# Reordering phase A of the decoder kernel: the router-side transpose of the normalised rows and its copies run earlier in the step on the Tensor and Scalar engines, and one normalisation runs earlier on the Vector engine

A Trainium2 kernel in raw Bass, reviewed for correctness before it was run.

## The reference

~~~python
import numpy as np
import jax
import jax.numpy as jnp
def _softmax(x, axis=-1):
    return jax.nn.softmax(x, axis=axis)
def _gelu(x):
    return jax.nn.gelu(x, approximate=True)
def _silu(x):
    return jax.nn.silu(x)
def _sigmoid(x):
    return jax.nn.sigmoid(x)
def _layernorm(x, axis=-1, eps=1e-05):
    m = jnp.mean(x, axis=axis, keepdims=True)
    v = jnp.var(x, axis=axis, keepdims=True)
    return (x - m) / jnp.sqrt(v + eps)
def _scatter_add(tgt, idx, src, axis=0):
    return tgt.at[idx].add(src)
def _segment_sum(src, seg, n):
    return jax.ops.segment_sum(src, seg, n)
kernel_name = 'mk_decoder_preln_d1_seqx_r8_b0f0e4'
def setup_inputs(seed: int=0):
    np.random.seed(seed)
    _w = jnp.asarray
    def _rec_inputs():
        import jax
        import jax.numpy as jnp
        _rk = jax.random.key(seed)
        x = 7.22e-05 + 1 * jax.random.normal(jax.random.fold_in(_rk, 1), (64, 64, 128), jnp.float32)
        _lenS = 64 - jax.random.randint(jax.random.fold_in(_rk, 7), (64,), 0, max(1, 64 // 4) + 1, jnp.int32)
        _lenS2 = 64 - jax.random.randint(jax.random.fold_in(_rk, 8), (64,), 0, max(1, 64 // 4) + 1, jnp.int32)
        _ctx_1024P = jax.random.normal(jax.random.fold_in(_rk, 11), (64, 16, 128), jnp.float32)
        _ctx_1024c = jax.random.dirichlet(jax.random.fold_in(_rk, 511), 0.3 * jnp.ones((16,), jnp.float32), (64, 64))
        _ctx_1024t = jnp.einsum('bsk,bkd->bsd', _ctx_1024c, _ctx_1024P)
        _ctx_1024t = _ctx_1024t * jax.lax.rsqrt(jnp.mean(jnp.square(_ctx_1024t)) + 1e-12) * 0.953939
        ctx_1024 = 4.13588e-05 + 0.999923 * (_ctx_1024t + 0.3 * jax.random.normal(jax.random.fold_in(_rk, 611), (64, 64, 128), jnp.float32))
        return (x, ctx_1024)
    x, ctx_1024 = _rec_inputs()
    def _L0_attn_setup():
        import jax, jax.numpy as jnp
        import numpy as np
        import math
        B, S, D, H = (4, 256, 128, 16)
        DK = D // H
        key = jax.random.key(seed)
        ks = jax.random.split(key, 5)
        scale = 1.0 / math.sqrt(D)
        return {'x': jax.random.normal(ks[0], (B, S, D), dtype=jnp.float32), 'Wv': jax.random.normal(ks[1], (D, D), dtype=jnp.float32) * scale, 'bv': jax.random.normal(ks[2], (D,), dtype=jnp.float32) * scale, 'Wo': jax.random.normal(ks[3], (D, D), dtype=jnp.float32) * scale, 'bo': jax.random.normal(ks[4], (D,), dtype=jnp.float32) * scale}
    _L0_attn_all = _L0_attn_setup()
    _L0_attn_in = {k: v for k, v in _L0_attn_all.items() if k in ('Wv', 'bv', 'Wo', 'bo')}
    del _L0_attn_all
    def _L0_xattn_setup():
        import jax, jax.numpy as jnp
        import numpy as np
        NUM_UNITS = 128
        NUM_HEADS = 16
        key = jax.random.key(seed)
        kq, kk, kv = jax.random.split(key, 3)
        B, T, U = (4, 256, NUM_UNITS)
        return {'querys': jax.random.normal(kq, (B, T, U), dtype=jnp.float32), 'keys': jax.random.normal(kk, (B, T, U), dtype=jnp.float32), 'values': jax.random.normal(kv, (B, T, U), dtype=jnp.float32)}
    _L0_xattn_all = _L0_xattn_setup()
    _L0_xattn_in = {k: v for k, v in _L0_xattn_all.items() if k in ()}
    del _L0_xattn_all
    def _L0_ffn_setup():
        import jax, jax.numpy as jnp
        import numpy as np
        B, T, C, I, E = (4, 256, 128, 352, 7)
        def _swiglu(h, w1, w2, w3):
            return jax.nn.silu(h @ w1.T) * (h @ w3.T) @ w2.T
        key = jax.random.key(seed)
        ks = jax.random.split(key, 9)
        sc_c = 1.0 / np.sqrt(C)
        sc_i = 1.0 / np.sqrt(I)
        return {'x': jax.random.normal(ks[0], (B, T, C), jnp.float32), 'router_w': jax.random.normal(ks[1], (E, C), jnp.float32) * sc_c, 'routing_bias': jnp.zeros((E,), jnp.float32), 'sw1': jax.random.normal(ks[2], (I, C), jnp.float32) * sc_c, 'sw2': jax.random.normal(ks[3], (C, I), jnp.float32) * sc_i, 'sw3': jax.random.normal(ks[4], (I, C), jnp.float32) * sc_c, 'ew1': jax.random.normal(ks[5], (E, I, C), jnp.float32) * sc_c, 'ew2': jax.random.normal(ks[6], (E, C, I), jnp.float32) * sc_i, 'ew3': jax.random.normal(ks[7], (E, I, C), jnp.float32) * sc_c}
    _L0_ffn_all = _L0_ffn_setup()
    _L0_ffn_in = {k: v for k, v in _L0_ffn_all.items() if k in ('router_w', 'routing_bias', 'sw1', 'sw2', 'sw3', 'ew1', 'ew2', 'ew3')}
    del _L0_ffn_all
    return {'x': x, 'ctx_1024': ctx_1024, 'L0_attn_Wv': _L0_attn_in['Wv'], 'L0_attn_bv': _L0_attn_in['bv'], 'L0_attn_Wo': _L0_attn_in['Wo'], 'L0_attn_bo': _L0_attn_in['bo'], 'L0_ffn_router_w': _L0_ffn_in['router_w'], 'L0_ffn_routing_bias': _L0_ffn_in['routing_bias'], 'L0_ffn_sw1': _L0_ffn_in['sw1'], 'L0_ffn_sw2': _L0_ffn_in['sw2'], 'L0_ffn_sw3': _L0_ffn_in['sw3'], 'L0_ffn_ew1': _L0_ffn_in['ew1'], 'L0_ffn_ew2': _L0_ffn_in['ew2'], 'L0_ffn_ew3': _L0_ffn_in['ew3']}
def reference(x, ctx_1024, L0_attn_Wv, L0_attn_bv, L0_attn_Wo, L0_attn_bo, L0_ffn_router_w, L0_ffn_routing_bias, L0_ffn_sw1, L0_ffn_sw2, L0_ffn_sw3, L0_ffn_ew1, L0_ffn_ew2, L0_ffn_ew3):
    import jax
    import jax.numpy as jnp
    def _L0_attn_ref(x, Wv, bv, Wo, bo):
        import jax, jax.numpy as jnp
        import numpy as np
        import math
        B, S, D, H = (4, 256, 128, 16)
        DK = D // H
        b, s, d = x.shape
        h, dk = (H, DK)
        p = jnp.einsum('bsd,ed->bse', x, Wv) + bv
        p = p.reshape(b, s, h, dk).transpose(0, 2, 1, 3)
        q = k = v = p
        scores = jnp.einsum('bhqd,bhkd->bhqk', q, k) / math.sqrt(dk)
        attn = jax.nn.softmax(scores, axis=-1)
        out = jnp.einsum('bhqk,bhkd->bhqd', attn, v)
        out = out.reshape(b, s, h * dk)
        return jnp.einsum('bsd,ed->bse', out, Wo) + bo
    def _L0_xattn_ref(querys, keys, values):
        import jax, jax.numpy as jnp
        import numpy as np
        NUM_UNITS = 128
        NUM_HEADS = 16
        B, Tq, U = querys.shape
        Tk = keys.shape[1]
        H = NUM_HEADS
        D = U // H
        q = querys.reshape(B, Tq, H, D).transpose(2, 0, 1, 3)
        k = keys.reshape(B, Tk, H, D).transpose(2, 0, 1, 3)
        v = values.reshape(B, Tk, H, D).transpose(2, 0, 1, 3)
        scores = jnp.einsum('hbqd,hbkd->hbqk', q, k) / jnp.sqrt(jnp.float32(D))
        probs = jax.nn.softmax(scores, axis=3)
        out = jnp.einsum('hbqk,hbkd->hbqd', probs, v)
        return out.transpose(1, 2, 0, 3).reshape(B, Tq, H * D)
    def _L0_ffn_ref(x, router_w, routing_bias, sw1, sw2, sw3, ew1, ew2, ew3):
        import jax, jax.numpy as jnp
        import numpy as np
        B, T, C, I, E = (4, 256, 128, 352, 7)
        def _swiglu(h, w1, w2, w3):
            return jax.nn.silu(h @ w1.T) * (h @ w3.T) @ w2.T
        b, t, c = x.shape
        shared_out = _swiglu(x, sw1, sw2, sw3)
        logits = jnp.clip(x @ router_w.T + routing_bias, -50.0, 50.0)
        probs = jax.nn.sigmoid(logits)
        num_switched = 1
        topk_probs, topk_idx = jax.lax.top_k(probs, num_switched)
        topk_probs = jnp.clip(topk_probs, 1e-08, 1.0 - 1e-08)
        xf = x.reshape(-1, c)
        sel = topk_idx.reshape(-1)
        p = topk_probs.reshape(-1)
        switched = jnp.zeros_like(xf)
        n_experts = ew1.shape[0]
        for e in range(n_experts):
            y = _swiglu(xf, ew1[e], ew2[e], ew3[e])
            w = jnp.where(sel == e, p, 0.0)
            switched = switched + w[:, None] * y
        switched = switched.reshape(b, t, c)
        total_weight = 0.5 + topk_probs.sum(axis=-1)
        total_weight = jnp.clip(total_weight[..., None] + 1e-08, 0.5, 2.0)
        return 0.5 / total_weight * shared_out + switched / total_weight
    x = x + _L0_attn_ref(_layernorm(x, axis=-1), L0_attn_Wv, L0_attn_bv, L0_attn_Wo, L0_attn_bo)
    x = x + _L0_xattn_ref(_layernorm(x, axis=-1), ctx_1024, ctx_1024)
    x = x + _L0_ffn_ref(_layernorm(x, axis=-1), L0_ffn_router_w, L0_ffn_routing_bias, L0_ffn_sw1, L0_ffn_sw2, L0_ffn_sw3, L0_ffn_ew1, L0_ffn_ew2, L0_ffn_ew3)
    return x
_drawn_inputs = setup_inputs
def setup_inputs(seed=0):
    import zlib
    import numpy as np
    out = dict(_drawn_inputs(seed))
    spreads = {'L0_ffn_routing_bias': (0.0, 0.1)}
    factors = {}
    for name, (base, spread) in spreads.items():
        noise = np.random.default_rng([zlib.crc32(name.encode()), seed]).standard_normal(out[name].shape)
        drawn = base * np.exp(spread * noise) if base else spread * noise
        out[name] = jnp.asarray(drawn.astype(out[name].dtype))
    for name, factor in factors.items():
        out[name] = (out[name] * factor).astype(out[name].dtype)
    return out
~~~

## The kernel before

This version passed the check below.

Parts that the change does not touch are left out, as marked.

~~~python
from contextlib import ExitStack
import concourse.bass as bass
from concourse import mybir
P = 128
D = 128
S = 64
B = 64
H = 16
DK = D // H
NB = P // S
U = B // NB
G = 2
HG = H // G
HP = H // 2
E = 7
NE = E + 1
I = 352
NTOK = B * S
CH = 3
LAST = I - (CH - 1) * P
SLOTS = (NTOK + E * (P - 1)) // P
NROW = 4
ROW = 2 * D + 2
WT, TOK = 2 * D, 2 * D + 1
VW = 2 * NB * (DK + 1)
VALL = 384
NOWHERE = 1.0e6
EPS = 1e-5
KNEE = 8.0
Q_KNEE = 1.0 + 2.718281828459045 ** -KNEE
F32 = mybir.dt.float32
I32 = mybir.dt.int32
ALU = mybir.AluOpType
ACT = mybir.ActivationFunctionType
AX = mybir.AxisListType
def build(nc, x, ctxk, ctxv, wv, bv, wo, bo, rw, rb, wup, wdn, ident, hmask, tri, small, tokens, out):
    ctx = ExitStack()
    with ctx:
        def sb(name, shape, dt=F32):
            return ctx.enter_context(nc.sbuf_tensor(name, shape, dt))
        sems = {}
        def sem(name):
            if name not in sems:
                sems[name] = ctx.enter_context(nc.semaphore(name))
# ... lines 45 to 50 left out
        h_all = sb("h_all", [P, U, D])
        hT_all = sb("hT_all", [P, U, D])
        wup_sb = sb("wup_sb", [P, NE, 2 * I])
        wdn_sb = sb("wdn_sb", [P, NE, CH, D])
# ... lines 55 to 59 left out
        rb_sb = sb("rb_sb", [P, E])
        id_sb = sb("id_sb", [P, P])
        hmask_sb = sb("hmask_sb", [P, HG + 2])
        tri_sb = sb("tri_sb", [P, 2, P])
# ... lines 64 to 74 left out
        rs = {k: sb(f"rs_{k}", [P, 1]) for k in "psx"}
        xn = {k: sb(f"xn_{k}", [P, D]) for k in "psx"}
        xnT = sb("xnT", [P, D])
        pn = sb("pn", [P, D])
# ... lines 79 to 88 left out
        onT = sb("onT", [P, D])
        hT = sb("hT", [P, D])
        bank = [ctx.enter_context(nc.psum_tensor(f"bank{i}", [P, 512], F32)) for i in range(8)]
        ps_s = {"s": [bank[0], bank[1]], "x": [bank[2], bank[3]]}
        ps_o = {"s": bank[4], "x": bank[5]}
        ps_xT = ps_p = ps_pT = bank[6][:, 0:P]
        ps_r = bank[6][:, 512 - U * E:].rearrange("p (u e) -> p u e", e=E)
        ps_qT = ps_oT = ps_wo = ps_hT = bank[7][:, 0:P]
        rowb = [sb(f"rowb{i}", [P, ROW]) for i in range(NROW)]
        place = [sb(f"place{i}", [P, 1], I32) for i in range(NROW)]
# ... lines 99 to 128 left out
        DELAY = {"n": 0, "p": 1, "s": 2, "o": 3, "w": 4, "x": 5, "y": 6, "r": 7}
        A_STEPS, A_PEEL, A_LOOP_END = U + 7, 8, U
# ... lines 131 to 153 left out
        def early_unit(u):
            return isinstance(u, int) and u < 2
        def first_unit(u):
            return isinstance(u, int) and u < 1
        block = ctx.enter_context(nc.Block())
        o_dram = nc.dram_tensor("attention_out", (U, NB, H, S, DK), F32, kind="Internal").ap()
        o_rows = o_dram.rearrange("u b h q d -> (u b h q d)").rearrange("(u p c) -> u p c", p=P, c=D)
        hs_dram = nc.dram_tensor("sorted_rows", (SLOTS * P, ROW), F32, kind="Internal").ap()
        hs_tiles = hs_dram.rearrange("(s p) c -> p s c", p=P)
        @block.sync
        def _(sp):
            xv = x.rearrange("(u p) d -> p u d", p=P)
            load(sp, x_all[:, 0:2, :], xv[:, 0:2, :], "l_x0")
            load(sp, id_sb[:], ident, "l_first")
            load(sp, wv_sb[:], wv, "l_first")
            load(sp, bv_sb[:], bv.partition_broadcast(P), "l_first")
# ... lines 170 to 213 left out
        N_FIRST, N_SECOND, N_ROUTER = 16 * 5, 16 * 2, 16 * 4
# ... lines 215 to 220 left out
        def _(pool):
# ... lines 222 to 249 left out
            def body(u, par, live):
                if live("r"):
                    rstd("x", u["r"])
                if live("x"):
                    if first_unit(u["x"]):
                        pool.wait_ge(sem("l_ctx"), 32)
                    by_head("x", par["x"], ck_all[:, u["x"], :].rearrange("p (g k) -> p g k", g=G), u["x"])
# ... lines 257 to 267 left out
                if live("p"):
                    if first_unit(u["p"]):
                        pool.wait_ge(sem("l_first"), N_FIRST)
                    pool.wait_ge(sem("p_xn"), at(u["p"]))
# ... lines 272 to 274 left out
                if live("r"):
                    wait_apart(pool, ("x_xn", at(u["r"])))
                    nc.gpsimd.tensor_copy(h_all[:, u["r"], :], xn["x"][:]).then_inc(sem("x_h"), 1)
            phase_a(pool, body)
            pool.wait_ge(sem("prefilled"), 16 * (U + 1))
# ... lines 280 to 283 left out
                    in_=rowb[p][:, :], in_offset=None).then_inc(sem(f"b_sent{p}"), 16)
            steps(pool, send, U, 0, 0, turn=NROW)
            def put(s, p):
                wait_apart(pool, ("f_y", at(s + U)))
                pool.indirect_dma_start(
                    out=out, out_offset=bass.IndirectOffsetOnAxis(ap=token[p][:, 0:1], axis=0),
                    in_=yrow[p][:, :], in_offset=None,
                    bounds_check=NTOK - 1, oob_is_err=False).then_inc(sem(f"c_put{p}"), 16)
            steps(pool, put, SLOTS, 0, SLOTS % NROW, turn=NROW)
            for q in range(NROW):
                pool.wait_ge(sem(f"c_put{q}"), 16 * len(range(q, SLOTS, NROW)))
        @block.tensor
        def _(pe):
            pe.wait_ge(sem("l_first"), N_FIRST)
            pe.wait_ge(sem("zeros"), 1)
            pe.wait_ge(sem("v_ones"), 8)
            def scores(k, par, u, g):
                if g == 0:
                    pe.wait_ge(sem(f"{k}_khd"), at(u))
                    pe.wait_ge(sem(f"{k}_qbd"), at(u))
                if not first_unit(u):
                    pe.wait_ge(sem(f"{k}_prT{g}"), at(u) - 1)
                nc.tensor.matmul(ps_s[k][g][:, :], q_bd[k][par][:, g, :],
                                 k_hd[k][par][:, g, :, :].rearrange("p h k -> p (h k)"),
                                 start=True, stop=True).then_inc(sem(f"{k}_sc"), 1)
            def turn(k, u, g):
                pe.wait_ge(sem(f"{k}_exp{g}"), at(u))
                for i in range(4):
                    last = nc.tensor.transpose(ps_s[k][g][:, i * P:(i + 1) * P],
                                               pr[k][:, g, 2 * i:2 * i + 2, :].rearrange("p h k -> p (h k)"), id_sb[:])
                last.then_inc(sem(f"{k}_turn{g}"), 1)
            def weigh(k, par, u, g):
                pe.wait_ge(sem(f"{k}_prT{g}"), at(u))
                if g == 0:
                    pe.wait_ge(sem(f"{k}_v"), at(u))
                    if not first_unit(u):
                        pe.wait_ge(sem(f"{k}_on"), at(u) - 1)
                for i in range(4):
                    at_col = (4 * g + i) * VW
                    last = nc.tensor.matmul(ps_o[k][:, at_col:at_col + P], prT[k][:, g, i, :],
                                            v_bd[k][par][:, at_col:at_col + P], start=True, stop=True)
                last.then_inc(sem(f"{k}_pv"), 1)
            def reached(u, ahead):
                return min(at(u) + ahead, U) if isinstance(u, int) else at(u) + ahead
            def body(u, par, live):
                if live("p"):
                    pe.wait_ge(sem("p_xn"), at(u["p"]))
                    if not first_unit(u["p"]):
                        pe.wait_ge(sem("s_qbd"), at(u["p"]) - 1)
                    nc.tensor.transpose(ps_xT, xn["p"][:], id_sb[:]).then_inc(sem("p_xT"), 1)
                if live("x"):
                    pe.wait_ge(sem("s_xn"), at(u["x"]))
                    if not (isinstance(u["x"], int) and u["x"] < 3):
                        pe.wait_ge(sem("r_hTall"), at(u["x"]) - 3)
                    nc.tensor.transpose(ps_qT, xn["s"][:], id_sb[:]).then_inc(sem("s_qT"), 1)
                if live("s"):
                    scores("s", par["s"], u["s"], 0)
                if live("y"):
                    turn("x", u["y"], 0)
                if live("w"):
                    if first_unit(u["w"]):
                        pe.wait_ge(sem("l_second"), N_SECOND)
                    pe.wait_ge(sem(f"w_rows{par['w']}"), at(u["w pair"]) * 16)
                    if not first_unit(u["w"]):
                        pe.wait_ge(sem("x_qbd"), at(u["w"]) - 1)
                    nc.tensor.transpose(ps_oT, orow[par["w"]][:], id_sb[:]).then_inc(sem("s_oT"), 1)
                if live("s"):
                    scores("s", par["s"], u["s"], 1)
                if live("y"):
                    turn("x", u["y"], 1)
                if live("p"):
                    pe.wait_ge(sem("p_xnT"), at(u["p"]))
                    nc.tensor.matmul(ps_p, xnT[:], wv_sb[:], start=True, stop=True).then_inc(sem("p_p"), 1)
                if live("w"):
                    pe.wait_ge(sem("s_onT"), at(u["w"]))
                    nc.tensor.matmul(ps_wo, onT[:], wo_sb[:], start=True, stop=True).then_inc(sem("s_wo"), 1)
                if live("y"):
                    weigh("x", par["y"], u["y"], 0)
                    weigh("x", par["y"], u["y"], 1)
                if live("x"):
                    scores("x", par["x"], u["x"], 0)
                if live("s"):
                    turn("s", u["s"], 0)
                if live("p"):
                    pe.wait_ge(sem("p_pn"), at(u["p"]))
                    nc.tensor.transpose(ps_pT, pn[:], id_sb[:]).then_inc(sem("p_T"), 1)
                if live("x"):
                    scores("x", par["x"], u["x"], 1)
                if live("s"):
                    turn("s", u["s"], 1)
                if live("r"):
                    pe.wait_ge(sem("x_xn"), at(u["r"]))
                    pe.wait_ge(sem("s_x"), reached(u["r"], 3))
                    pe.wait_ge(sem("x_qbd"), reached(u["r"], 2))
                    if not live("x"):
                        pe.wait_ge(sem("r_hTall"), at(u["r"]) - 1)
                    nc.tensor.transpose(ps_hT, xn["x"][:], id_sb[:]).then_inc(sem("r_hT"), 1)
                if live("s"):
                    weigh("s", par["s"], u["s"], 0)
                    weigh("s", par["s"], u["s"], 1)
                if live("r"):
                    pe.wait_ge(sem("r_hTs"), at(u["r"]))
                    pe.wait_ge(sem("s_qbd"), reached(u["r"], 6))
                    nc.tensor.matmul(ps_r[:, u["r"], :], hT[:], rw_sb[:], start=True, stop=True).then_inc(sem("r_r"), 1)
            phase_a(pe, body)
            pe.wait_ge(sem("l_w"), 16 * (1 + CH))
            pe.wait_ge(sem("overlap_zero"), 1)
            pe.wait_ge(sem("r_hTall"), U)
            def up(n, p, weights, tokens):
                for ps, first, done in ((ps_gate, 0, "f_gate"), (ps_up, I, "f_up")):
                    for c in range(CH):
                        start = first + min(c * P, I - P)
                        last = nc.tensor.matmul(ps[p][:, c * P:(c + 1) * P], weights[:, start:start + P], tokens,
                                                start=True, stop=True)
                    last.then_inc(sem(done), 1)
            def down(n, p, expert):
                pe.wait_ge(sem("f_g"), at(n))
                if not early_unit(n):
                    pe.wait_ge(sem("f_y"), at(n) - 2)
                for c in range(CH):
                    last = nc.tensor.matmul(ps_y[p], gT[p][:, c, :], wdn_sb[:, expert, c, :], start=(c == 0), stop=(c == CH - 1))
                last.then_inc(sem("f_down"), 1)
            def shared_up(n, p):
                up(n, p, wup_sb[:, E, :], hT_all[:, n, :])
            def shared(n, p):
                down(n, p, E)
                if not (isinstance(n, int) and n + 2 >= U):
                    shared_up(n + 2, p)
            shared_up(0, 0)
            shared_up(1, 1)
            pe.wait_ge(sem("l_router"), N_ROUTER)
            pe.wait_ge(sem("chosen"), 1)
            by_et = rt["oh"][:].rearrange("p u e -> p e u")
            nc.tensor.matmul(ps_pre, tri_sb[:, 0, :], by_et, start=True, stop=True)
            nc.tensor.matmul(ps_tot, tri_sb[:, 1, :], by_et, start=True, stop=True).then_inc(sem("counted"), 1)
            steps(pe, shared, U, 4, 2)
            def to_hT(s, p):
                pe.wait_ge(sem("c_fx"), at(s))
                if not early_unit(s):
                    pe.wait_ge(sem("f_hT"), at(s) - 2)
                nc.tensor.transpose(ps_fhT[p], fx[p][:], id_sb[:]).then_inc(sem("c_hT"), 1)
            def routed_up(s, p):
                pe.wait_ge(sem("c_w"), at(s))
                pe.wait_ge(sem("f_hT"), at(s))
                up(s + U, p, wtile[p][:], fhT[p][:])
            def routed(s, p):
                tail = isinstance(s, int)
                down(s + U, p, expert_of(s, mybir.EngineType.PE))
                if not (tail and s + 3 >= SLOTS):
                    to_hT(s + 3, 1 - p)
                if not (tail and s + 2 >= SLOTS):
                    routed_up(s + 2, p)
            pe.wait_ge(sem("experts"), 1)
            to_hT(0, 0)
            to_hT(1, 1)
            routed_up(0, 0)
            to_hT(2, 0)
            routed_up(1, 1)
            steps(pe, routed, SLOTS, 2, 4)
        @block.scalar
        def _(act):
            act.wait_ge(sem("ready"), 1)
            nc.scalar.activation(warm[:], mhalf[:], ACT.Exp)
            act.wait_ge(sem("zeros"), 1)
            def block_diagonal(k, par, u, src, wait):
                act.wait_ge(sem(wait), at(u))
                if k == "s":
                    if not early_unit(u):
                        act.wait_ge(sem("s_sc"), at(u) * 2 - 4)
                elif not first_unit(u):
                    act.wait_ge(sem("x_sc"), at(u) * 2 - 2)
                for g in range(G):
                    for b in range(NB):
                        last = nc.scalar.copy(q_bd[k][par][S * b:S * (b + 1), g, S * b:S * (b + 1)],
                                              src[S * g:S * (g + 1), S * b:S * (b + 1)])
                last.then_inc(sem(f"{k}_qbd"), 1)
            def exp(k, u, g):
                act.wait_ge(sem(f"{k}_sub{g}"), at(u))
                nc.scalar.activation(pr[k][:, g, :, :], pr[k][:, g, :, :], ACT.Exp,
                                     scale=float(DK) ** -0.5).then_inc(sem(f"{k}_exp{g}"), 1)
            def turned(k, u, g):
                act.wait_ge(sem(f"{k}_turn{g}"), at(u))
                if not first_unit(u):
                    act.wait_ge(sem(f"{k}_pv"), 2 * at(u) - 3 + g)
                nc.scalar.copy(prT[k][:, g, :, :].rearrange("p i q -> p (i q)"), ps_s[k][g][:, :]).then_inc(sem(f"{k}_prT{g}"), 1)
            def body(u, par, live):
                if live("p"):
                    act.wait_ge(sem("p_xT"), at(u["p"]))
                    nc.scalar.copy(xnT[:], ps_xT).then_inc(sem("p_xnT"), 1)
                if live("x"):
                    block_diagonal("x", par["x"], u["x"], ps_qT, "s_qT")
                if live("w"):
                    act.wait_ge(sem("s_oT"), at(u["w"]))
                    nc.scalar.copy(onT[:], ps_oT).then_inc(sem("s_onT"), 1)
                if live("y"):
                    turned("x", u["y"], 0)
                    turned("x", u["y"], 1)
                if live("s"):
                    exp("s", u["s"], 0)
                    exp("s", u["s"], 1)
                if live("p"):
                    act.wait_ge(sem("p_pn"), at(u["p"]))
                    if not early_unit(u["p"]):
                        act.wait_ge(sem("s_pv"), at(u["p"]) * 2 - 4)
                    for b in range(NB):
                        for h2 in range(2):
                            src = pn[S * b:S * (b + 1), :].rearrange("p (a c d) -> p a c d", a=HP, c=2)[:, :, h2, :]
                            last = nc.scalar.copy(v_slots(v_bd["s"][par["p"]], h2)[:, :, b, :], src)
                    last.then_inc(sem("s_v"), 1)
                    act.wait_ge(sem("p_T"), at(u["p"]))
                    if not first_unit(u["p"]):
                        act.wait_ge(sem("s_khd"), at(u["p"]) - 1)
                    for g in range(G):
                        for b in range(NB):
                            last = nc.scalar.copy(pT[S * b:S * (b + 1), g, :], ps_pT[S * g:S * (g + 1), S * b:S * (b + 1)])
                    last.then_inc(sem("p_pT"), 1)
                if live("s"):
                    turned("s", u["s"], 0)
                if live("p"):
                    block_diagonal("s", par["p"], u["p"], ps_pT, "p_T")
                if live("s"):
                    turned("s", u["s"], 1)
                if live("r"):
                    act.wait_ge(sem("r_hT"), at(u["r"]))
                    if not first_unit(u["r"]):
                        act.wait_ge(sem("r_r"), at(u["r"]) - 1)
                    nc.scalar.copy(hT[:], ps_hT).then_inc(sem("r_hTs"), 1)
                    nc.scalar.copy(hT_all[:, u["r"], :], ps_hT).then_inc(sem("r_hTall"), 1)
                if live("x"):
                    exp("x", u["x"], 0)
                    exp("x", u["x"], 1)
            phase_a(act, body)
            def silu(n, p):
                act.wait_ge(sem("f_gate"), at(n))
                if not early_unit(n):
                    act.wait_ge(sem("f_down"), at(n) - 2)
                nc.scalar.activation(gT[p][:].rearrange("p c q -> p (c q)"), ps_gate[p][:, 0:CH * P],
                                     ACT.Silu).then_inc(sem("f_act"), 1)
            act.wait_ge(sem("clipped"), 1)
            nc.scalar.activation(rt["q"][:], rt["cl"][:], ACT.Exp, scale=-1.0).then_inc(sem("exped"), 1)
            steps(act, silu, U, 2, 0)
            def tile_weights(s, p):
                act.wait_ge(sem("f_up"), at(s + U) - 2)
                nc.scalar.copy(wtile[p][:], wup_sb[:, expert_of(s, mybir.EngineType.Activation), :]).then_inc(sem("c_w"), 1)
            def routed_hT(s, p):
                act.wait_ge(sem("c_hT"), at(s))
                act.wait_ge(sem("f_up"), at(s + U) - 2)
                nc.scalar.copy(fhT[p][:], ps_fhT[p]).then_inc(sem("f_hT"), 1)
            def routed(s, p):
                if not (isinstance(s, int) and s + 1 >= SLOTS):
                    silu(s + (U + 1), 1 - p)
                if not (isinstance(s, int) and s + 3 >= SLOTS):
                    routed_hT(s + 3, 1 - p)
                    tile_weights(s + 3, 1 - p)
            act.wait_ge(sem("experts"), 1)
            tile_weights(0, 0)
            tile_weights(1, 1)
            routed_hT(0, 0)
            routed_hT(1, 1)
            silu(U, 0)
            routed_hT(2, 0)
            tile_weights(2, 0)
            steps(act, routed, SLOTS, 3, 3)
        @block.vector
        def _(dve):
            done = [0]
            def link(ins):
                done[0] += 1
                ins.then_inc(sem("chain"), 1)
                dve.wait_ge(sem("chain"), done[0])
            def moments(k, src, u):
                nc.vector.bn_stats(st[k][:], src).then_inc(sem(f"{k}_st"), 1)
            def mean_variance(k, u):
                wait_apart(dve, (f"{k}_st", at(u)))
                nc.vector.bn_aggr(mv[k][:], st[k][:]).then_inc(sem(f"{k}_mv"), 1)
            def variance_eps(k, u):
                dve.wait_ge(sem(f"{k}_mv"), at(u))
                nc.vector.tensor_scalar(ve[k][:], mv[k][:, 1:2], EPS, None, ALU.add).then_inc(sem(f"{k}_ve"), 1)
            def normed(k, src, u):
                dve.wait_ge(sem(f"{k}_rs"), at(u))
                nc.vector.tensor_scalar(xn[k][:], src, mv[k][:, 0:1], rs[k][:, 0:1], ALU.subtract, ALU.mult).then_inc(sem(f"{k}_xn"), 1)
            def scores_of(k, g):
                return ps_s[k][g][:, :].rearrange("p (h k) -> p h k", h=HG)
            def maximum(k, u, g):
                dve.wait_ge(sem(f"{k}_sc"), 2 * at(u) - 1 + g)
                nc.vector.tensor_reduce(mx[k][:, g, :], scores_of(k, g), AX.X, ALU.max).then_inc(sem(f"{k}_mx"), 1)
            def soften(k, u, g):
                dve.wait_ge(sem(f"{k}_mx"), 2 * at(u) - 1 + g)
                if not first_unit(u):
                    dve.wait_ge(sem(f"{k}_turn{g}"), at(u) - 1)
                nc.vector.tensor_tensor(pr[k][:, g, :, :], scores_of(k, g), mx[k][:, g, :].unsqueeze(2).broadcast_to([P, HG, S]),
                                        ALU.subtract).then_inc(sem(f"{k}_sub{g}"), 1)
            def sums(k, b):
                return ps_o[k][S * b:S * (b + 1), 0:HP * VW].rearrange("p (a b c d) -> p a b c d", a=HP, b=NB, c=2)[:, :, b, :, :]
            def invert(k, u):
                dve.wait_ge(sem(f"{k}_pv"), 2 * at(u))
                for b in range(NB):
                    last = nc.vector.reciprocal(rden[k][S * b:S * (b + 1), :, :], sums(k, b)[:, :, :, DK])
                last.then_inc(sem(f"{k}_rden"), 1)
            def normalise(k, u):
                dve.wait_ge(sem(f"{k}_rden"), at(u))
                if k == "s" and not first_unit(u):
                    dve.wait_ge(sem("s_out"), 16 * NB * (at(u) - 1))
                for b in range(NB):
                    rows = slice(S * b, S * (b + 1))
                    last = nc.vector.tensor_tensor(on[k][rows, :, :, :], sums(k, b)[:, :, :, 0:DK],
                                                   rden[k][rows, :, :].unsqueeze(3).broadcast_to([S, HP, 2, DK]), ALU.mult)
                last.then_inc(sem(f"{k}_on"), 1)
            def body(u, par, live):
                x_of = lambda k: x_all[:, u[k], :]
                if live("o"):
                    invert("s", u["o"])
                if live("r"):
                    if not first_unit(u["r"]):
                        dve.wait_ge(sem("r_hT"), at(u["r"]) - 1)
                        dve.wait_ge(sem("x_h"), at(u["r"]) - 1)
                    normed("x", x_all[:, u["r"], :], u["r"])
                if live("o"):
                    normalise("s", u["o"])
                if live("s"):
                    maximum("s", u["s"], 0)
                if live("n"):
                    if isinstance(u["n"], int) and u["n"] in X_LOADS:
                        dve.wait_ge(sem(X_LOADS[u["n"]]), 16)
                    moments("p", x_all[:, u["n"], :], u["n"])
                if live("s"):
                    soften("s", u["s"], 0)
                    maximum("s", u["s"], 1)
                if live("p"):
                    if first_unit(u["p"]):
                        dve.wait_ge(sem("l_first"), N_FIRST)
                    dve.wait_ge(sem("p_p"), at(u["p"]))
                    if not first_unit(u["p"]):
                        dve.wait_ge(sem("p_T"), at(u["p"]) - 1)
                        dve.wait_ge(sem("s_v"), at(u["p"]) - 1)
                    nc.vector.tensor_tensor(pn[:], ps_p, bv_sb[:], ALU.add).then_inc(sem("p_pn"), 1)
                if live("s"):
                    soften("s", u["s"], 1)
                if live("n"):
                    mean_variance("p", u["n"])
                if live("w"):
                    dve.wait_ge(sem("p_xb"), at(u["w"]))
                    dve.wait_ge(sem("s_wo"), at(u["w"]))
                    nc.vector.tensor_tensor(x_of("w"), ps_wo, x_of("w"), ALU.add).then_inc(sem("s_x"), 1)
                if live("n"):
                    variance_eps("p", u["n"])
                if live("w"):
                    wait_apart(dve, ("s_x", at(u["w"])))
                    moments("s", x_of("w"), u["w"])
                    mean_variance("s", u["w"])
                if live("y"):
                    invert("x", u["y"])
                if live("w"):
                    variance_eps("s", u["w"])
                if live("n"):
                    if not first_unit(u["n"]):
                        dve.wait_ge(sem("p_xT"), at(u["n"]) - 1)
                    normed("p", x_all[:, u["n"], :], u["n"])
                if live("y"):
                    normalise("x", u["y"])
                if live("x"):
                    maximum("x", u["x"], 0)
                if live("y"):
                    dve.wait_ge(sem("x_on"), at(u["y"]))
                    nc.vector.tensor_tensor(x_of("y"), x_of("y"), on["x"][:].rearrange("p a b d -> p (a b d)"), ALU.add).then_inc(sem("x_x"), 1)
                if live("x"):
                    soften("x", u["x"], 0)
                if live("y"):
                    wait_apart(dve, ("x_x", at(u["y"])))
                    moments("x", x_of("y"), u["y"])
                if live("x"):
                    maximum("x", u["x"], 1)
                if live("y"):
                    mean_variance("x", u["y"])
                if live("w"):
                    if not first_unit(u["w"]):
                        dve.wait_ge(sem("s_qT"), at(u["w"]) - 1)
                    normed("s", x_of("w"), u["w"])
                if live("x"):
                    soften("x", u["x"], 1)
                if live("y"):
                    variance_eps("x", u["y"])
            X_LOADS = {0: "l_x0", 2: "l_x1", A_PEEL - 1: "l_x2"}
            phase_a(dve, body)
            def gated(n, p):
                dve.wait_ge(sem("f_act"), at(n))
                dve.wait_ge(sem("f_up"), at(n))
                g = gT[p][:].rearrange("p c q -> p (c q)")
                nc.vector.tensor_tensor(g, g, ps_up[p][:, 0:CH * P], ALU.mult).then_inc(sem("f_g"), 1)
            def shared_row(n, p, q, sent):
                if sent is not None:
                    dve.wait_ge(sem(f"b_sent{q}"), sent)
                nc.vector.tensor_copy(rowb[q][:, 0:D], h_all[:, n, :])
                nc.vector.tensor_copy(rowb[q][:, WT:ROW], meta[:, n, :])
                nc.vector.tensor_copy(place[q][:], r1["pos"][:, n:n + 1] if isinstance(n, int) else r1["pos"][:, bass.ds(n, 1)])
                dve.wait_ge(sem("f_down"), at(n))
                nc.vector.scalar_tensor_tensor(
                    rowb[q][:, D:2 * D], ps_y[p], r1["c1"][:, n:n + 1] if isinstance(n, int) else r1["c1"][:, bass.ds(n, 1)],
                    x_all[:, n, :], ALU.mult, ALU.add).then_inc(sem("f_y"), 1)
                dve.wait_ge(sem("f_y"), at(n))
            def b_step(n, k, sent):
                if not (isinstance(n, int) and n + 1 >= U):
                    gated(n + 1, (k + 1) % 2)
                if not first_unit(n):
                    shared_row(n - 1, (k - 1) % 2, (k - 1) % NROW, sent)
            bce = lambda a: a.unsqueeze(2).broadcast_to([P, U, E])
            bcu = lambda a: a.unsqueeze(1).broadcast_to([P, U, E])
            dve.wait_ge(sem("r_r"), U)
            dve.wait_ge(sem("l_router"), N_ROUTER)
            link(nc.vector.tensor_tensor(rt["l"][:], ps_r, bcu(rb_sb[:, :]), ALU.add))
            nc.vector.tensor_scalar(rt["cl"][:], rt["l"][:], -50.0, 50.0, ALU.max, ALU.min).then_inc(sem("clipped"), 1)
            dve.wait_ge(sem("exped"), 1)
            link(nc.vector.tensor_scalar(rt["q"][:], rt["q"][:], 1.0, None, ALU.add))
            nc.vector.tensor_scalar(rt["ml"][:], rt["cl"][:], KNEE, None, ALU.min)
            link(nc.vector.tensor_scalar(rt["t"][:], rt["q"][:], Q_KNEE, Q_KNEE, ALU.min, ALU.subtract))
            link(nc.vector.scalar_tensor_tensor(rt["key"][:], rt["t"][:], -8.0, rt["ml"][:], ALU.mult, ALU.add))
            link(nc.vector.tensor_reduce(r1["max"][:], rt["key"][:], AX.X, ALU.max))
            link(nc.vector.tensor_tensor(rt["eq"][:], rt["key"][:], bce(r1["max"][:, :]), ALU.is_ge))
            link(nc.vector.tensor_tensor(rt["t"][:], rt["eq"][:], bcu(first_wins), ALU.mult))
            link(nc.vector.tensor_reduce(r1["win"][:], rt["t"][:], AX.X, ALU.max))
            nc.vector.tensor_tensor(rt["oh"][:], rt["t"][:], bce(r1["win"][:, :]), ALU.is_equal).then_inc(sem("chosen"), 1)
            dve.wait_ge(sem("chosen"), 1)
            gated(0, 0)
            b_step(0, 0, None)
            weights = [
                lambda: nc.vector.tensor_tensor(rt["pr"][:], rt["q"][:], rt["oh"][:], ALU.mult),
                lambda: nc.vector.tensor_reduce(r1["q"][:], rt["pr"][:], AX.X, ALU.add),
                lambda: nc.vector.reciprocal(r1["p"][:], r1["q"][:]),
                lambda: nc.vector.tensor_scalar(r1["p"][:], r1["p"][:], 1e-8, 1.0 - 1e-8, ALU.max, ALU.min),
                lambda: nc.vector.tensor_scalar(r1["tw"][:], r1["p"][:], 0.5, 1e-8, ALU.add, ALU.add),
                lambda: nc.vector.tensor_scalar(r1["tw"][:], r1["tw"][:], 0.5, 2.0, ALU.max, ALU.min),
                lambda: nc.vector.reciprocal(r1["rtw"][:], r1["tw"][:]),
                lambda: nc.vector.tensor_scalar(r1["c1"][:], r1["rtw"][:], 0.5, None, ALU.mult),
                lambda: nc.vector.tensor_tensor(meta[:, :, 0], r1["rtw"][:], r1["p"][:], ALU.mult)]
            flat = lambda a: a.rearrange("p e u -> p (e u)")
            tot = ps_tot.rearrange("p (e u) -> p e u", e=E)
            places = [
                lambda: nc.vector.tensor_reduce(e1["n"][:], tot, AX.X, ALU.add),
                lambda: nc.vector.tensor_tensor(et["cmp"][:], e1["n"][:, :].unsqueeze(2).broadcast_to([P, E, U]),
                                                thr.unsqueeze(1).broadcast_to([P, E, U]), ALU.is_gt),
                lambda: nc.vector.tensor_reduce(e1["tiles"][:], et["cmp"][:], AX.X, ALU.add),
                lambda: nc.vector.scalar_tensor_tensor(et["pad"][:, 1:E, 0], e1["tiles"][:, 0:E - 1], float(P),
                                                       e1["n"][:, 0:E - 1], ALU.mult, ALU.subtract),
                lambda: nc.vector.tensor_tensor_scan(flat(et["incl"][:]), ps_tot, flat(et["pad"][:]), 0.0, ALU.add, ALU.add),
                lambda: nc.vector.tensor_tensor(flat(et["pos"][:]), flat(et["incl"][:]), ps_pre, ALU.add),
                lambda: nc.vector.tensor_tensor(et["pos"][:], et["pos"][:], rt["oh"][:].rearrange("p u e -> p e u"), ALU.mult),
                lambda: nc.vector.tensor_reduce(r1["pos"][:], et["pos"][:].rearrange("p e u -> p u e"), AX.X, ALU.add)]
            nc.vector.tensor_copy(meta[:, :, 1], tok_sb[:])
            dve.wait_ge(sem("counted"), 1)
            dve.wait_ge(sem("pad_zero"), 1)
            for k in range(max(len(weights), len(places))):
                for name, run in (("weight_steps", weights), ("place_steps", places)):
                    if k < len(run):
                        if k > 0:
                            dve.wait_ge(sem(name), k)
                        run[k]().then_inc(sem(name), 1)
            dve.wait_ge(sem("weight_steps"), len(weights))
            dve.wait_ge(sem("place_steps"), len(places))
            dve.wait_ge(sem("x_h"), U)
            PEEL = 6
# ... lines 744 to 769 left out
            def c_step(s, k, landed, put):
                if not (isinstance(s, int) and s + 1 >= SLOTS):
                    gated(s + (U + 1), (k + 1) % 2)
                if landed is not None:
                    routed_in(s + 4, k % 2, landed)
                if not first_unit(s):
                    routed_row(s - 1, (k - 1) % 2, (k - 1) % NROW, put)
            for s in range(3):
# ... lines 778 to 789 left out
def kernel(**inputs):
# ... lines 791 to 815 left out
    aps = [nc.dram_tensor(k, v.shape, mybir.dt.from_np(v.dtype), kind="ExternalInput").ap() for k, v in arrays.items()]
    out = nc.dram_tensor("out", (NTOK, D), F32, kind="ExternalOutput").ap()
# ... lines 818 to 821 left out
~~~

## The change

The change shortens the critical path of a software-pipelined step in the attention phase. The `r` stage's transpose into `ps_hT` moves ahead of the cross-attention scores on the Tensor engine, and the two copies out of it (`hT`, `hT_all`) move up beside the `p` stage work on the Scalar engine, so bank 7 is released sooner for the next unit. On the Vector engine, `normed("s", ...)` runs before `soften("x", ..., 0)`, so the query transpose of the next step finds its input ready. The semaphores and their counts are meant to stay as they were.

~~~diff
--- before.py
+++ after.py
@@ -359,26 +359,26 @@
                     nc.tensor.matmul(ps_wo, onT[:], wo_sb[:], start=True, stop=True).then_inc(sem("s_wo"), 1)
                 if live("y"):
                     weigh("x", par["y"], u["y"], 0)
                     weigh("x", par["y"], u["y"], 1)
-                if live("x"):
-                    scores("x", par["x"], u["x"], 0)
-                if live("s"):
-                    turn("s", u["s"], 0)
-                if live("p"):
-                    pe.wait_ge(sem("p_pn"), at(u["p"]))
-                    nc.tensor.transpose(ps_pT, pn[:], id_sb[:]).then_inc(sem("p_T"), 1)
-                if live("x"):
-                    scores("x", par["x"], u["x"], 1)
-                if live("s"):
-                    turn("s", u["s"], 1)
                 if live("r"):
                     pe.wait_ge(sem("x_xn"), at(u["r"]))
                     pe.wait_ge(sem("s_x"), reached(u["r"], 3))
                     pe.wait_ge(sem("x_qbd"), reached(u["r"], 2))
                     if not live("x"):
                         pe.wait_ge(sem("r_hTall"), at(u["r"]) - 1)
                     nc.tensor.transpose(ps_hT, xn["x"][:], id_sb[:]).then_inc(sem("r_hT"), 1)
+                if live("x"):
+                    scores("x", par["x"], u["x"], 0)
+                if live("s"):
+                    turn("s", u["s"], 0)
+                if live("p"):
+                    pe.wait_ge(sem("p_pn"), at(u["p"]))
+                    nc.tensor.transpose(ps_pT, pn[:], id_sb[:]).then_inc(sem("p_T"), 1)
+                if live("x"):
+                    scores("x", par["x"], u["x"], 1)
+                if live("s"):
+                    turn("s", u["s"], 1)
                 if live("s"):
                     weigh("s", par["s"], u["s"], 0)
                     weigh("s", par["s"], u["s"], 1)
                 if live("r"):
@@ -489,8 +489,14 @@
                         for h2 in range(2):
                             src = pn[S * b:S * (b + 1), :].rearrange("p (a c d) -> p a c d", a=HP, c=2)[:, :, h2, :]
                             last = nc.scalar.copy(v_slots(v_bd["s"][par["p"]], h2)[:, :, b, :], src)
                     last.then_inc(sem("s_v"), 1)
+                if live("r"):
+                    act.wait_ge(sem("r_hT"), at(u["r"]))
+                    if not first_unit(u["r"]):
+                        act.wait_ge(sem("r_r"), at(u["r"]) - 1)
+                    nc.scalar.copy(hT[:], ps_hT).then_inc(sem("r_hTs"), 1)
+                    nc.scalar.copy(hT_all[:, u["r"], :], ps_hT).then_inc(sem("r_hTall"), 1)
                     act.wait_ge(sem("p_T"), at(u["p"]))
                     if not first_unit(u["p"]):
                         act.wait_ge(sem("s_khd"), at(u["p"]) - 1)
                     for g in range(G):
@@ -502,14 +508,8 @@
                 if live("p"):
                     block_diagonal("s", par["p"], u["p"], ps_pT, "p_T")
                 if live("s"):
                     turned("s", u["s"], 1)
-                if live("r"):
-                    act.wait_ge(sem("r_hT"), at(u["r"]))
-                    if not first_unit(u["r"]):
-                        act.wait_ge(sem("r_r"), at(u["r"]) - 1)
-                    nc.scalar.copy(hT[:], ps_hT).then_inc(sem("r_hTs"), 1)
-                    nc.scalar.copy(hT_all[:, u["r"], :], ps_hT).then_inc(sem("r_hTall"), 1)
                 if live("x"):
                     exp("x", u["x"], 0)
                     exp("x", u["x"], 1)
             phase_a(act, body)
@@ -645,21 +645,21 @@
                     maximum("x", u["x"], 0)
                 if live("y"):
                     dve.wait_ge(sem("x_on"), at(u["y"]))
                     nc.vector.tensor_tensor(x_of("y"), x_of("y"), on["x"][:].rearrange("p a b d -> p (a b d)"), ALU.add).then_inc(sem("x_x"), 1)
-                if live("x"):
-                    soften("x", u["x"], 0)
-                if live("y"):
-                    wait_apart(dve, ("x_x", at(u["y"])))
-                    moments("x", x_of("y"), u["y"])
-                if live("x"):
-                    maximum("x", u["x"], 1)
-                if live("y"):
-                    mean_variance("x", u["y"])
                 if live("w"):
                     if not first_unit(u["w"]):
                         dve.wait_ge(sem("s_qT"), at(u["w"]) - 1)
                     normed("s", x_of("w"), u["w"])
+                if live("x"):
+                    soften("x", u["x"], 0)
+                if live("y"):
+                    wait_apart(dve, ("x_x", at(u["y"])))
+                    moments("x", x_of("y"), u["y"])
+                if live("x"):
+                    maximum("x", u["x"], 1)
+                if live("y"):
+                    mean_variance("x", u["y"])
                 if live("x"):
                     soften("x", u["x"], 1)
                 if live("y"):
                     variance_eps("x", u["y"])
~~~

## The check

The check is the build for the chip, then a run in the instruction-level simulator with its race detector on. The run must end, and the outputs must be finite and agree with the reference within bounds. The ways it can end:

A. it passes
B. a data race: two accesses to the same memory (SBUF, PSUM or DRAM) that nothing orders, a PSUM bank conflict among them
C. a semaphore race: a wait that different increments can meet, or an increment or clear that is not ordered with a wait and can change what the wait sees
D. deadlock or hang: instructions wait on each other for ever, whether the build finds the cycle, the simulator stops, or the run times out
E. NaN or inf turns up in an output or on the way
F. wrong values: finite, but they differ from the reference by more than the check allows
G. a read of memory that was never written or still holds another tile's data, or an access out of bounds
H. the build refuses the kernel: no space, an operand or instruction that the hardware rules do not allow, or a check of the builder such as low-precision accumulation
I. the chip stops the program with an error

## The review, before the run

**Scalar engine, `p` and `r` blocks (least trust).** The moved block begins with `if live("r"):` and sits directly after `last.then_inc(sem("s_v"), 1)`. That point is the middle of the old `if live("p"):` block.

The lines that follow keep their indentation: `act.wait_ge(sem("p_T"), at(u["p"]))`, the `s_khd` wait, the four copies into `pT`, and `last.then_inc(sem("p_pT"), 1)`. They now belong to `if live("r"):`. The later `if live("p"): block_diagonal("s", ...)` is still under `p`.

With `DELAY` p = 1 and r = 7, and U = 4096/128 = 32:
- `p` is live in steps 1 to 32.
- `r` is live in steps 7 to 38.
- In steps 1 to 6 the Scalar engine therefore neither writes `pT` nor increments `p_pT`.
- In steps 33 to 38 it would wait for `p_T` at 33 and above, while the Tensor engine gives only 32 increments. This assumes `u` holds non-live stages too.

**Who needs `p_pT`.** No visible line of the Tensor, Vector or Scalar programs waits on it. The Scalar engine's wait on `s_khd` before it overwrites `pT` shows that the producer of `s_khd` reads `pT`. That is the Pool engine's `by_head("s", ...)`, in the lines left out, so the wait on `p_pT` must be there.

**Trace of the first steps:**
- Step 1: Scalar copies `xnT`, fills `v_bd`, skips the `pT` copies, and runs `block_diagonal("s", ...)`, so `s_qbd` = 1 and `p_pT` = 0.
- Pool waits for `p_pT` >= 1 for unit 0, so `s_khd` stays 0.
- Step 2, Tensor: `scores("s", ..., 0)` does `pe.wait_ge(sem(f"{k}_khd"), at(u))`, which is `s_khd` >= 1. It stops there.
- Step 2, Vector: `maximum("s", 0, 0)` waits for `s_sc` >= 1. It stops.
- Step 2, Scalar: `exp("s", 0, 0)` waits for `s_sub0` >= 1, which `soften` would give after `s_sc`. It stops.

The first `p_pT` increment now lies in Scalar's step 7, behind that step 2 wait. The cycle is Scalar on Vector, Vector on Tensor, Tensor on Pool, Pool on Scalar.

**Could something fail earlier?** Bank 6 is shared by `ps_xT`, `ps_p` and `ps_pT`. The next transpose into it still waits for `s_qbd`, after the last remaining read, so no PSUM conflict precedes the stop. `pn` is protected by `p_T` and `s_v`. The unwritten `pT` is not read, because Pool is held.

A Python failure at build is possible only if `u` omits stages that are not live. The stages are selected by a `live` function, so `u` most likely holds every key.

**Tensor reorder.** `ps_hT` shares bank 7 with `ps_qT`, `ps_oT` and `ps_wo`. In a step t the `r` transpose waits for `s_x` at t-3, this step's `w` unit, and for `x_qbd` at t-4, this step's `x` unit. Both producers run before anything that needs the moved transpose. The next `ps_qT` waits for `r_hTall`. This respects the bank-by-quadrant rule in the Trainium skill's page "PSUM — Partial Sum Buffer". Safe.

**`hT` and `ps_r`.** The copy into `hT` still waits for `r_r` of the previous unit. The router matmul waits for `r_hTs` and for this step's `s_qbd`. Safe.

**Vector reorder.** `normed("s", ...)` needs `s_rs`, which follows `variance_eps("s", ...)` earlier in the same body, and `s_qT` of the previous unit. Neither depends on the operations it overtook. `mv`, `rs` and `xn` are kept separately per stage, so nothing is overwritten. Safe.

**Numerics, shapes, dtypes.** No operand, shape or arithmetic changes.

Chances: A 1%, B 1%, C 1%, D 93%, E 0.5%, F 0.5%, G 1%, H 2%, I 0%.

Forecast: D

## The result

The version deadlocked.

~~~text
DeadlockException: Deadlock detected!
simulate(): machine quiescent with 27 timeline(s) still parked — deadlock:
  core 0 I-1965: parked on SemWait { wait: SyncWait { sync_type: semaphore, id: 191, ant_name: Some("s_sub0"), wait_mode: sem_ge_imm, wait_value: Some(1), wait_reg: None }, receive_overhead_ns: 8 }
  core 0 I-1967: parked on DeviceAcquire { device: Engine { engine: Activation, component: WAIT_STAGE }, role: OTHER, parts: DeviceParts { mask: 65535, mode: 0 } }
  core 0 I-1969: parked on DeviceAcquire { device: Engine { engine: Activation, component: WAIT_STAGE }, role: OTHER, parts: DeviceParts { mask: 65535, mode: 0 } }
  core 0 I-1970: parked on DeviceAcquire { device: Engine { engine: Activation, component: WAIT_STAGE }, role: OTHER, parts: DeviceParts { mask: 65535, mode: 0 } }
  core 0 I-1971: parked on DeviceAcquire { device: Engine { engine: Activation, component: WAIT_STAGE }, role: OTHER, parts: DeviceParts { mask: 65535, mode: 0 } }
  core 0 I-1972: parked on DeviceAcquire { device: Engine { engine: Activation, component: WAIT_STAGE }, role: OTHER, parts: DeviceParts { mask: 65535, mode: 0 } }
  core 0 I-1974: parked on DeviceAcquire { device: Engine { engine: Activation, component: WAIT_STAGE }, role: OTHER, parts: DeviceParts { mask: 65535, mode: 0 } }
  core 0 I-1976: parked on DeviceAcquire { device: Engine { engine: Activation, component: WAIT_STAGE }, role: OTHER, parts: DeviceParts { mask: 65535, mode: 0 } }
  core 0 I-1977: parked on DeviceAcquire { device: Engine { engine: Activation, component: WAIT_STAGE }, role: OTHER, parts: DeviceParts { mask: 65535, mode: 0 } }
  core 0 I-1983: parked on DeviceAcquire { device: Engine { engine: Activation, component: ISSUE_QUEUE }, role: OTHER, parts: DeviceParts { mask: 65535, mode: 0 } }
  core 0 I-2752: parked on SemWait { wait: SyncWait { sync_type: semaphore, id: 133, ant_name: Some("s_sc"), wait_mode: sem_ge_imm, wait_value: Some(1), wait_reg: None }, receive_overhead_ns: 7 }
  core 0 I-2754: parked on DeviceAcquire { device: Engine { engine: DVE, component: WAIT_STAGE }, role: OTHER, parts: DeviceParts { mask: 65535, mode: 0 } }
  core 0 I-2756: parked on DeviceAcquire { device: Engine { engine: DVE, component: WAIT_STAGE }, role: OTHER, parts: DeviceParts { mask: 65535, mode: 0 } }
  core 0 I-2758: parked on DeviceAcquire { device: Engine { engine: DVE, component: WAIT_STAGE }, role: OTHER, parts: DeviceParts { mask: 65535, mode: 0 } }
  core 0 I-2761: parked on DeviceAcquire { device: En
~~~

## The repair

A later version passed the same check. Against the failing version:

~~~diff
--- before.py
+++ after.py
@@ -490,18 +490,19 @@
                             src = pn[S * b:S * (b + 1), :].rearrange("p (a c d) -> p a c d", a=HP, c=2)[:, :, h2, :]
                             last = nc.scalar.copy(v_slots(v_bd["s"][par["p"]], h2)[:, :, b, :], src)
                     last.then_inc(sem("s_v"), 1)
                 if live("r"):
                     act.wait_ge(sem("r_hT"), at(u["r"]))
                     if not first_unit(u["r"]):
                         act.wait_ge(sem("r_r"), at(u["r"]) - 1)
                     nc.scalar.copy(hT[:], ps_hT).then_inc(sem("r_hTs"), 1)
                     nc.scalar.copy(hT_all[:, u["r"], :], ps_hT).then_inc(sem("r_hTall"), 1)
+                if live("p"):
                     act.wait_ge(sem("p_T"), at(u["p"]))
                     if not first_unit(u["p"]):
                         act.wait_ge(sem("s_khd"), at(u["p"]) - 1)
                     for g in range(G):
                         for b in range(NB):
                             last = nc.scalar.copy(pT[S * b:S * (b + 1), g, :], ps_pT[S * g:S * (g + 1), S * b:S * (b + 1)])
                     last.then_inc(sem("p_pT"), 1)
                 if live("s"):
                     turned("s", u["s"], 0)
~~~

## Why

**The lines.** Before the change, the Scalar engine's `if live("p"):` block ran from the wait on `p_pn`, through the copies into `v_bd` and `last.then_inc(sem("s_v"), 1)`, to the copies into `pT` and `last.then_inc(sem("p_pT"), 1)`. The change put `if live("r"):` and its two copies right after the `s_v` increment. The lines from `act.wait_ge(sem("p_T"), at(u["p"]))` to the `p_pT` increment kept their indentation, so they became the tail of the `r` block.

**The counts.** `DELAY` gives p = 1, s = 2 and r = 7, and U = 64 // 2 = 32. Stage `p` is therefore live in steps 1 to 32 and `r` in steps 7 to 38. In steps 1 to 6 nothing fills `pT` and nothing increments `p_pT`. The first such increment now stands in the Scalar engine's step 7.

**Order of events, each engine in code order.**
- Scalar, step 1: it copies `xnT`, fills `v_bd` and runs `block_diagonal("s", ...)`, so `s_qbd` reaches 1.
- Scalar, step 2: after the `xnT` copy comes `exp("s", u["s"], 0)`, which waits for `s_sub0` >= 1. This wait stands ahead of the step 7 `p_pT` increment.
- Vector, step 2: `maximum("s", u["s"], 0)` is its first live operation. It waits for `s_sc` >= 2·1 − 1 + 0 = 1. The `soften` that increments `s_sub0` stands after it.
- Tensor, step 2: `scores("s", ..., 0)` waits for `s_khd` >= 1 before the matmul that increments `s_sc`.
- Pool: the producer of `s_khd` must wait for the first `p_pT`. That line is left out above. It is inferred from the Scalar engine's wait on `s_khd` before it refills `pT`.

So Scalar waits for Vector, Vector for Tensor, Tensor for Pool, and Pool for a Scalar increment that stands behind Scalar's own wait.

The tool message fits. The Scalar engine's head instruction is parked on `s_sub0` with `wait_value: Some(1)`, and the Vector engine's on `s_sc` with `wait_value: Some(1)`. The instructions parked on `WAIT_STAGE` and `ISSUE_QUEUE` are queued behind those two.

**The repair.** One line is added, `if live("p"):`, ahead of the wait on `p_T`. The `pT` copies run again for every live `p` unit from step 1, so `p_pT` is incremented 32 times and each increment comes before the `s` stage that needs it. This cures the fault: it restores the missing data movement and its signal, and loosens no wait.

**Lines not at fault.** The repair leaves the rest of the change in place, and that version passes. The earlier `ps_hT` transpose on Tensor, the earlier copies out of `ps_hT` on Scalar and the earlier `normed("s", ...)` on Vector therefore do not cause the failure.

**Not settled.** The printed message breaks off before any Tensor or Pool instruction, so the `s_khd` and `p_pT` links come from the code and from the repair. The misplaced lines would also have run in steps 33 to 38, where `p` is over. With `at` counting from 1, and if `u["p"]` keeps counting past 31, they would have asked for a `p_T` of 33 or more when Tensor gives 32. The run stopped long before that (not run). The build did not fail on `u["p"]` in those steps, since the simulator was reached.

## On a chip

The same program would hang on a chip, because the waits form a cycle that no timing can break. The Trainium skill's page "Debugging Trainium Hangs" lists an unsatisfiable set of semaphore waits as a cause of hangs, which the runtime reports once the execution timeout expires. This rests on the code and that page; no chip run is shown.

## The review in hindsight

The review named the fault and the right letter. The deciding step was reading the diff by indentation: the moved block sits at "the middle of the old `if live("p"):` block", and the lines after it "now belong to `if live("r"):`". From there it set the live ranges of the two stages side by side, steps 1 to 32 against 7 to 38, and followed the missing `p_pT` increment to a stop in step 2.

Its trace predicted the two semaphore waits in the printed part of the tool's list: Scalar on `s_sub0` >= 1 and Vector on `s_sc` >= 1. It also said openly that the Pool wait on `p_pT` was inferred, its line being left out, and gave the reason, the Scalar engine's own wait on `s_khd` before it reuses `pT`.

It judged the Tensor and Vector reorders safe, and the repaired version, which keeps both, passed. No real flaw stands out.

## What to carry to other kernels

When a guarded block is moved into the middle of another guarded block, read which condition owns each line after the insertion point; the lines that did not move can change owner. Then compare the trips on which the old and the new condition hold, and recount every increment inside. In a software pipeline, an increment that first comes several steps late can stop every engine, because the waits of the steps between stand ahead of it in program order.
